# A change to a kernel

A Trainium2 kernel in raw Bass for eight cores. Each change is traced through the code before it is run; then its result is given, and at the end why.

## The inputs

From the reference program:

~~~python
kernel_name = 'mk_seq_postln_d1_jaxref_1024_9dcb24'
def setup_inputs(seed: int = 0):
    np.random.seed(seed)
    _w = jnp.asarray
    def _L0_attn_setup():
        import jax, jax.numpy as jnp
        import numpy as np
        B, S, D = (4, 2048, 1024)
        key = jax.random.key(seed)
        k1, k2 = jax.random.split(key)
        x = jax.random.normal(k1, (B, S, D), dtype=jnp.float32)
        W = jax.random.normal(k2, (2 * D, D), dtype=jnp.float32) * 0.02
        return {'x': x, 'W': W}
    _L0_attn_in = _L0_attn_setup()
    def _L0_ffn_setup():
        import jax, jax.numpy as jnp
        import numpy as np
        DIM = 1024
        def _reference_tuple_inner(x, W_r, W_k, W_v, mu_r, mu_k):
            B, T, C = x.shape
            x_prev = jnp.concatenate([jnp.zeros((B, 1, C), x.dtype), x[:, :-1, :]], axis=1)
            xr = mu_r * x + (1.0 - mu_r) * x_prev
            xk = mu_k * x + (1.0 - mu_k) * x_prev
            r = jax.nn.sigmoid(jnp.einsum('btc,dc->btd', xr, W_r))
            k = jnp.einsum('btc,dc->btd', xk, W_k)
            k_act = jnp.square(jax.nn.relu(k))
            out = r * jnp.einsum('btc,dc->btd', k_act, W_v)
            new_state = x[:, -1, :]
            return (out, new_state)
        key = jax.random.key(seed)
        ks = jax.random.split(key, 6)
        B, T, C = (8, 2048, DIM)
        x = jax.random.normal(ks[0], (B, T, C), dtype=jnp.float32)
        s = 1.0 / np.sqrt(C)
        W_r = jax.random.uniform(ks[1], (C, C), jnp.float32, -s, s)
        W_k = jax.random.uniform(ks[2], (C, C), jnp.float32, -s, s)
        W_v = jax.random.uniform(ks[3], (C, C), jnp.float32, -s, s)
        mu_r = jax.random.uniform(ks[4], (C,), jnp.float32)
        mu_k = jax.random.uniform(ks[5], (C,), jnp.float32)
        return {'x': x, 'W_r': W_r, 'W_k': W_k, 'W_v': W_v, 'mu_r': mu_r, 'mu_k': mu_k}
    _L0_ffn_in = _L0_ffn_setup()
    _d = {
        "L0_attn_x": _L0_attn_in["x"],
        "L0_attn_W": _L0_attn_in["W"],
        "L0_ffn_W_r": _L0_ffn_in["W_r"],
        "L0_ffn_W_k": _L0_ffn_in["W_k"],
        "L0_ffn_W_v": _L0_ffn_in["W_v"],
        "L0_ffn_mu_r": _L0_ffn_in["mu_r"],
        "L0_ffn_mu_k": _L0_ffn_in["mu_k"],
    }
    _x0 = _d["L0_attn_x"]
    _d["L0_attn_x"] = jax.random.normal(jax.random.fold_in(jax.random.key(seed), 1), (8, 2048, 1024), dtype=_x0.dtype)
    del _x0
    return _d
~~~

## The kernel

This version passes the check below. Parts that the changes do not touch are left out, as marked.

~~~python
import contextlib
import itertools
import numpy as np
import concourse.bass as bass
import concourse.mybir as mybir
from concourse.bass_utils import run_bass_kernel_spmd
F32 = mybir.dt.float32
BF16 = mybir.dt.bfloat16
AF = mybir.ActivationFunctionType
ALU = mybir.AluOpType
AX = mybir.AxisListType
S, D = 2048, 1024
# ... lines 13 to 16 left out
KB = 1024
# ... lines 18 to 20 left out
ORDER = [15, 3, 14, 2, 13, 1, 0, 12, 11, 10, 9, 8, 7, 6, 5, 4]
LAST = ORDER[-1]
POS = {q: p for p, q in enumerate(ORDER)}
def build_program():
    nc = bass.Bass("TRN2", target_bir_lowering=False)
    def din(name, shape):
        return nc.dram_tensor(name, shape, F32, kind="ExternalInput").ap()
# ... lines 28 to 33 left out
    y_d = nc.dram_tensor("y", [S, D], F32, kind="ExternalOutput").ap()
    x1_d = nc.dram_tensor("x1", [S, D], F32, kind="Internal").ap()
    x1t_d = nc.dram_tensor("x1t", [D, S + 128], F32, kind="Internal").ap()
    wc_d = nc.dram_tensor("wc", [3, 2, 7, 512, 512], BF16, kind="Internal").ap()
# ... lines 38 to 44 stand in the diff
    def hilo(name, n, w, off):
        hi = at(name + "H", [128, n * w], BF16, off).rearrange("p (c w) -> p c w", w=w)
        lo = at(name + "L", [128, n * w], BF16, off + 2 * n * w).rearrange("p (c w) -> p c w", w=w)
        return hi, lo
# ... lines 49 to 52 left out
    XT = [hilo("XT0", 8, 512, oA), hilo("XT1", 8, 512, oB), hilo("XT2", 8, 512, oC), hilo("XT3", 8, 512, oE)]
# ... lines 54 to 57 left out
    STA = at("STA", [128, NST * 516], F32, oST)
    STG = [STA[:, i * 516:i * 516 + 513] for i in range(NST)]
    FOUR = [STA.rearrange("p (s w) -> p s w", w=516)[:, 0:4, 0:512],
            at("STB", [128, 2048], F32, oB + 16 * KB).rearrange("p (s w) -> p s w", w=512)]
    XS1 = at("XS1", [128, 4096], F32, oE + 16 * KB).rearrange("p (s w) -> p s w", w=512)
# ... lines 63 to 72 left out
    SBF = [at(f"SBF{e}", [128, 8192], BF16, o) for e, o in enumerate([oD, oG])]
    SB = [[tuple(b[:, p * 2048 + h * 1024:p * 2048 + (h + 1) * 1024].rearrange("p (m w) -> p m w", w=256)
                 for h in range(2)) for p in range(4)] for b in SBF]
    QSN = [at(f"QSN{i}", [128, 512], F32, oD + 16 * KB + i * 2 * KB) for i in range(3)]
    QOUT = [at(f"QOUT{i}", [128, 512], F32, o) for i, o in enumerate([oD + 22 * KB, oX, oX + 2 * KB])]
    QFIRST = [at(f"QFIRST{i}", [128, 512], F32, oE + i * 2 * KB) for i in range(8)]
    HL = [at(f"HL{i}", [128, 1024], BF16, oB + 24 * KB + i * 2 * KB).rearrange("p (h w) -> p h w", w=512)
# ... lines 80 to 86 left out
    Z = [at(f"Z{i}", [128, 1024], F32, oD + 12 * KB + i * 4 * KB) for i in range(2)]
# ... lines 88 to 91 left out
        return several(name, 7, w, off)
    UO_P = [[several(f"UOP{i}{h}", 3, 512, o + e * 3 * KB) for e, h in enumerate("HL")]
# ... lines 94 to 100 stand in the diff
        return u + 1 if u < EARLY else u - EARLY + 1
    WA = slots("WA", [oE + 16 * KB, oE + 24 * KB, oG + 8 * KB, oF + 8 * KB, oC, oF, oG])
    WB = slots("WB", [oA, oA + 8 * KB, oD + 16 * KB, oA + 24 * KB, oA + 16 * KB, oB + 24 * KB, oD + 8 * KB])
    W = [WA, WB, WA]
    AC = [[(seven(f"AC{b}{p}H", 256, o), seven(f"AC{b}{p}L", 256, o + 3584)) for p, o in enumerate(offs)]
# ... lines 106 to 114 left out
    IDN = at("IDN", [128, 128], F32, oM)
# ... lines 116 to 137 left out
    PS = [nc.alloc_psum_tensor(f"ps{i}", [128, 512], F32).ap() for i in range(8)]
    stack = contextlib.ExitStack()
    def sem(name):
        return stack.enter_context(nc.semaphore(name))
    ld_c = sem("ld_c")
    ld_x0 = [sem(f"ld_x0{i}") for i in range(2)]
    ld_h = [sem(f"ld_h{i}") for i in range(2)]
# ... lines 145 to 153 stand in the diff
    ld_w = [sem(f"ld_w{i}") for i in range(3)]
    ld_wg, ld_wm = sem("ld_wg"), sem("ld_wm")
    ld_t = [sem(f"ld_t{i}") for i in range(3)]
    ld_pt = [sem(f"ld_pt{i}") for i in range(5)]
    st_o = [sem(f"st_o{i}") for i in range(3)]
# ... lines 159 to 171 stand in the diff
    v_last = sem("v_last")
    v_rm, v_y, v_init = sem("v_rm"), sem("v_y"), sem("v_init")
    a_st, a_p, a_pt, a_exp, a_xt = sem("a_st"), sem("a_p"), sem("a_pt"), sem("a_exp"), sem("a_xt")
    a_w, a_mx, a_ac, a_u1, a_y = sem("a_w"), sem("a_mx"), sem("a_ac"), sem("a_u1"), sem("a_y")
    a_re, a_ka, a_sig = sem("a_re"), sem("a_ka"), sem("a_sig")
    a_sm, a_nm, a_sq = sem("a_sm"), sem("a_nm"), sem("a_sq")
    g_rs, g_nb, g_s, g_add = sem("g_rs"), sem("g_nb"), sem("g_s"), sem("g_add")
    g_step = sem("g_step")
# ... lines 180 to 182 left out
    CH = []
# ... lines 184 to 205 left out
    for n in range(len(CH)):
        i = ring_place(n)
        PLACE.append(i)
        OLD.append(last.get(i))
        last[i] = n
        times[i] = times.get(i, 0) + 1
        NTH.append(times[i])
    def landed(wait, n):
        wait(ld_st[PLACE[n]], 16 * NTH[n])
# ... lines 215 to 245 stand in the diff
            return [((0, 2), WY01[:, :, 0, p, :], WY01[:, :, 1, p, :]),
                    ((2, 3), WY[2][:, 0, p, :], WY[2][:, 1, p, :])]
        h, l = UO_P[uo_at(p)]
        return [((0, 3), h, l)]
    def sums_parts(k):
        kind, p = WU[k]
        if kind == "wv":
# ... lines 253 to 258 left out
    WPOS = (0, 1, 2, 3, 5, 6, 4)
    def k_sem(n):
        return n if n < 2 else n // 2 + 1
    def v_block(v):
        return 3 - v // 2
    PRODV = {1: ("11", 0), 2: ("12", 1), 3: (2, 2), 4: ("22", 6), 5: (3, 3), 6: (0, 4), 7: (1, 5)}
    ORDER_V = (1, 6, 7, 5, 2, 4, 3)
    GROUP = {1: 0, 2: 0, 6: 1, 7: 2, 5: 3, 3: 3, 4: 4}
    TIMES_V = (22, 11, 21, 12)
    def operand(t, p, what):
        if what == "11":
            return tuple(x[:, p, 0:256] for x in XT[t])
        if what == "12":
            return tuple(x[:, p + 4, 0:256] for x in XT[t])
# ... lines 273 to 278 stand in the diff
        return PS[vturn(v, k) % 8]
    def v_read(wait, turn):
        v, g = turn // 5, turn % 5
# ... lines 282 to 290 stand in the diff
        if t > 1:
            b = HL[m % 4]
            return b[:, 0, :], b[:, 1, :]
        w = slice(j * 512, (j + 1) * 512)
        return tuple(x[:, 2 * i + u, w] for x in V[t])
    def q_out(n):
        return QFIRST[n] if n < 8 else QOUT[1 + n % 2]
# ... lines 298 to 300 left out
        return sum(G(p) for p in ORDER[:POS[q]])
# ... lines 302 to 364 left out
        elif k in (6, 7, 5):
# ... lines 366 to 378 left out
    def pair_free(wait, x):
# ... lines 380 to 387 left out
        elif x > 0:
            wait(v_ac, 2 * x)
        else:
            wait(v_pt, first(8) + 3)
    def sync_program(sy):
        def load_pieces(u):
            if u < EARLY + 2:
                sy.wait_ge(pe_s, first(12) + 4)
            else:
                sy.wait_ge(v_w, ku(u) - 1)
            for k, d in enumerate(unit_of(u)):
                sy.dma_start(out=WS[u % 2][:, k, :], in_=d).then_inc(ld_u[u % 2], 16)
        def load(n):
            if OLD[n] is not None:
                old = CH[OLD[n]]
                if old[0] == "st":
                    sy.wait_ge(v_st, plain(OLD[n]))
# ... lines 405 to 411 stand in the diff
            n0, n1 = N[name]
            for n in range(n0 + a, n1 if b is None else n0 + b):
                load(n)
        def load_k(n):
            cc, h = CC[n // 2], n % 2
            sy.dma_start(out=WKS[n], in_=wk_d[cc * 128:(cc + 1) * 128, h * 512:(h + 1) * 512]).then_inc(ld_k[k_sem(n)], 16)
# ... lines 418 to 446 stand in the diff
                sy.dma_start(out=dst, in_=vs_d[t - 2, h, :, :]).then_inc(ld_v[t - 2], 16)
        def load_half(s, m, h, done):
            src = wc_d[s, h, WPOS[m], :, :].rearrange("(c p) w -> p c w", p=128)
            sy.dma_start(out=W[s][m][:, h], in_=src).then_inc(done, 16)
        def load_slot(s, m, done):
            for h in range(2):
                load_half(s, m, h, done)
# ... lines 454 to 464 left out
        def store_out(o):
            b, (i, j, u) = o // 8, QUARTERS[o % 8]
            t0 = tokens(2 * b) + i * 256
            if b < 4:
                sy.wait_ge(a_ka, o + 1)
                r0 = j * 512 + u * 256
                dst = ka_d[r0:r0 + 256, t0:t0 + 256].rearrange("(t p) s -> p t s", p=128)
                sy.dma_start(out=dst, in_=OUT[o % 3].rearrange("p (t s) -> p t s", s=256)).then_inc(st_o[o % 3], 16)
            else:
                sy.wait_ge(a_sig, o - 32 + 1)
                dst = r_d[t0 + u * 128:t0 + u * 128 + 128, j * 512:(j + 1) * 512]
# ... lines 476 to 498 left out
        for i, cc in enumerate(CC):
            sy.dma_start(out=FOUR[i // 4][:, i % 4, :], in_=x_rows(0, cc)).then_inc(ld_x0[i] if i < 2 else ld_k[i + 1], 16)
            load_k(2 * i)
            load_k(2 * i + 1)
        for p in range(4):
            for e in range(2):
                sy.dma_start(out=XS1[:, 2 * p + e, :], in_=x_rows(1, p + 4 * e)).then_inc(ld_h[p // 2], 16)
        sy.dma_start(out=IDN, in_=ident_d).then_inc(ld_c, 16)
# ... lines 507 to 530 stand in the diff
        def turn(q, g):
            k, w = first(q) + g, wid(q, g)
            sy.wait_ge(v_pt, k + 1)
            if OLDPT[k] is not None:
# ... lines 535 to 537 left out
        for q in ORDER:
# ... lines 539 to 550 left out
            elif q == 11:
                loads("xq1b", 1)
            elif q == 9:
# ... lines 554 to 556 left out
                load_unit(0)
# ... lines 558 to 579 stand in the diff
            s = b // 4
# ... lines 581 to 639 left out
    def gpsimd_program(gp):
# ... lines 641 to 691 left out
        def store_plain(u):
            gp.wait_ge(v_wp, ku(u) + 1)
            for h in range(2):
                gp.dma_start(out=wc_at(u, h, 0, 3), in_=UO_P[0][h]).then_inc(st_wp[0], 16)
        def store_sums(u):
# ... lines 697 to 734 stand in the diff
        for m, q in enumerate(ORDER):
            x = MIXES[after(q)] if after(q) in MIXES else None
            rstd(m)
            if q == LAST:
# ... lines 739 to 742 left out
            for i in range(2):
                gp.wait_ge(a_xt, 2 * m + i + 1)
                dst = x1t_d[i * 512:(i + 1) * 512, (q + 1) * 128:(q + 2) * 128].rearrange("(c p) s -> p c s", p=128)
                gp.dma_start(out=dst, in_=XTS[i].rearrange("p (c s) -> p c s", s=128)).then_inc(st_xt[i], 16)
# ... lines 747 to 769 left out
    def tensor_program(te):
# ... lines 771 to 778 left out
        for _ in range(15):
# ... lines 780 to 793 left out
        for i, cc in enumerate(CC):
            te.wait_ge(v_x, i + 1)
            te.wait_ge(v_k, 2 * i + 1)
            for j in range(8):
                if i == 0 and j < 4:
                    continue
                if j == 4:
                    te.wait_ge(v_k, 2 * i + 2)
                mm = triple(PS[j], wq_at(i, j), (x[0][:, cc, :], x[1][:, cc, :]), i == 0, i == 7)
                if i == 7:
                    mm.then_inc(pe_p, 1)
        for t in range(1, 4):
            x = XT[t]
            for j in range(8):
# ... lines 808 to 814 stand in the diff
            t, u = v_block(v), v % 2
            what, w = PRODV[k]
            ps, turn = vbank(v, k), vturn(v, k)
# ... lines 818 to 824 stand in the diff
                v_read(te.wait_ge, turn - 8)
            if v == 0 and k == 1:
# ... lines 827 to 841 stand in the diff
        def scores(blocks):
            for q, g in blocks:
                if (q, g) in ((15, 0), (11, 0), (7, 0), (3, 0)):
                    staged(N[{15: "xq3", 11: "xq2", 7: "xq1b", 3: "xq0"}[q]][1] - 1)
                x = XQ[q // 4]
                c = slice((q % 4) * 128, (q % 4 + 1) * 128)
# ... lines 848 to 854 left out
                for dc in range(NCH):
                    mm = triple(place(q, g), (x[0][:, dc, c], x[1][:, dc, c]),
# ... lines 857 to 970 left out
    def vector_program(ve):
# ... lines 972 to 976 left out
        def minus(out, high, full):
            return ve.scalar_tensor_tensor(out, high, -1.0, full, op0=ALU.mult, op1=ALU.add)
        def low_st(a, b):
            for n in range(a, b):
                hi, lo = CH[n][2:4]
                ve.wait_ge(a_st, plain(n))
                minus(lo, hi, STG[PLACE[n]][:, 0:512]).then_inc(v_st, 1)
# ... lines 984 to 990 left out
        def low_plain(k):
            ve.wait_ge(a_w, k + 1)
            for ab, hi, lo in plain_parts(k):
                ins = minus(lo, hi, span(pieces(k), ab))
            ins.then_inc(v_wp, 1)
        def t_sums(k):
            ve.wait_ge(a_w, k + 1)
            ve.wait_ge(v_wp, k + 1)
            b11, b21, b22, b12 = (pieces(k)[:, i, :] for i in range(4))
            ve.tensor_tensor(b11, b12, b11, op=ALU.subtract).then_inc(v_step, 1)
            ve.tensor_tensor(b12, b22, b12, op=ALU.subtract).then_inc(v_step, 1)
            done[0] += 2
            ve.wait_ge(v_step, done[0])
            step(ve.tensor_tensor(b22, b22, b11, op=ALU.subtract))
            ve.tensor_tensor(b21, b21, b22, op=ALU.subtract).then_inc(v_ts, 1)
        def low_sums(k):
            ve.wait_ge(a_t, k + 1)
            for ab, hi, lo in sums_parts(k):
                ins = minus(lo, hi, span(pieces(k), ab))
            ins.then_inc(v_w, 1)
# ... lines 1011 to 1023 stand in the diff
            done[0] += 2
            ve.wait_ge(v_step, done[0])
# ... lines 1026 to 1049 stand in the diff
            if v == 0 and o > 0:
# ... lines 1051 to 1059 stand in the diff
            ve.wait_ge(a_p, m + 1)
            minus(lo, hi, vbank(v, 2) if c == 11 else QOUT[(22, 21, 12).index(c)]).then_inc(v_p, 1)
# ... lines 1062 to 1064 left out
        for i in range(8):
            low_x0(i)
            low_k(2 * i)
            low_k(2 * i + 1)
            if i in (4, 6):
# ... lines 1070 to 1142 stand in the diff
        low_v(7, 12)
        low_st(*N["xq0"])
# ... lines 1145 to 1153 left out
        def low_p_t(q, g):
# ... lines 1155 to 1157 left out
            minus(h[:, w:2 * w], h[:, 0:w], prob(q, g)).then_inc(v_pt, 1)
# ... lines 1159 to 1210 left out
        for q in ORDER:
# ... lines 1212 to 1217 left out
            for i, (c, g) in enumerate(SCORES[q]):
                row_max(c, g)
                if i == 0:
                    low_probs(q, 2, 4)
                    if prev is not None:
                        normal(POS[prev], Z[POS[prev] % 2]).then_inc(v_x1, 1)
# ... lines 1224 to 1230 stand in the diff
                if i == 1 and q in UNIT_A:
                    low_sums(ku(UNIT_A[q]))
# ... lines 1233 to 1239 stand in the diff
                low_unit(MIXES[prev])
            if nxt is not None and not early:
                low_probs(nxt, 0, at_once(nxt))
            if q in CASTS:
                low_st(*CASTS[q])
# ... lines 1245 to 1251 left out
        def u2(n):
# ... lines 1253 to 1257 left out
        def u3(n):
# ... lines 1259 to 1348 left out
    def scalar_program(sc):
        def high_st(a, b):
            for n in range(a, b):
                landed(sc.wait_ge, n)
                sc.copy(CH[n][2], STG[PLACE[n]][:, 0:512]).then_inc(a_st, 1)
        def flat(t, a, b):
            return t[:, a:b, :].rearrange("p m w -> p (m w)")
        def high_k(n):
            i, h = n // 2, n % 2
            sc.wait_ge(ld_k[k_sem(n)], 16 if n < 2 else 32 if n < 4 else 48)
# ... lines 1359 to 1374 stand in the diff
        def high_t(k):
# ... lines 1376 to 1382 stand in the diff
            for ab, hi, lo in sums_parts(k):
                ins = sc.copy(hi, span(pieces(k), ab))
            ins.then_inc(a_t, 1)
        def high_x0(i):
            if i < 2:
                sc.wait_ge(ld_x0[i], 16)
# ... lines 1389 to 1412 stand in the diff
                sc.wait_ge(st_q[n % 2], 16 * (n // 2))
            sc.copy(q_out(n), PS[n % 8]).then_inc(a_q, 1)
        def q_store(n):
            sc.wait_ge(a_q, n + 1)
            t, j = n // 8, n % 8
            dst = q_d[j * 128:(j + 1) * 128, t * 512:(t + 1) * 512]
            sc.dma_start(out=dst, in_=q_out(n)).then_inc(st_q[n % 2], 16)
        def q_tiles(a, b):
            for n in range(a, b):
                q_evict(n)
# ... lines 1423 to 1454 stand in the diff
            high_x0(i)
            high_k(2 * i)
# ... lines 1457 to 1537 stand in the diff
            if g == 0:
                sc.wait_ge(v_negm, POS[q] + 1)
            p = there(q, g)
            if p is not None:
# ... lines 1542 to 1544 left out
        def high_p_t(q, g):
# ... lines 1546 to 1551 left out
            sc.copy(PH[PHI[k]][:, 0:w], prob(q, g)).then_inc(a_pt, 1)
# ... lines 1553 to 1742 left out
~~~

## The check

Each version is built for the chip and then run in the instruction-level simulator with its race detector on. The run must end, and the outputs must be finite and agree with the reference within bounds. A version can fail by a data race, a semaphore race, a deadlock, NaN or inf, wrong values, a read of memory that it has not written, or a refusal by the build. The simulator fills memory that was never written with NaN and refuses most reads of bytes that still belong to an earlier tile. The race detector takes semaphore waits and drains, with what follows from them, as order. Queue order serves between TensorE's matmuls and transposes, except in the row-tile case below; on another engine it does not order a compute instruction's write after an earlier compute instruction's read, whatever the distance. It also counts as data races, when nothing orders them, two engines on one PSUM bank and 32-partition quadrant, reads included; two matmuls from different row tiles of one tiling mode into one bank and quadrant; and two Pool instructions in which different Q7 cores both read or both write the same 16 partitions, the cores being counted from each operand's start partition. A wait on an engine's compute instruction covers its earlier compute instructions. Most reads of SBUF or PSUM bytes last written under another tensor's name are refused, padding included.

## Change 1, to the kernel above

~~~diff
--- before.py
+++ after.py
@@ -38,7 +38,7 @@
     ka_d = nc.dram_tensor("ka", [D, S], F32, kind="Internal").ap()
     r_d = nc.dram_tensor("r", [S, D], F32, kind="Internal").ap()
     q_d = nc.dram_tensor("q", [D, S], F32, kind="Internal").ap()
-    ss_d = nc.dram_tensor("ss", [3, 128, 8192], BF16, kind="Internal").ap()
+    s0_d = nc.dram_tensor("s0", [128, 8192], BF16, kind="Internal").ap()
     vs_d = nc.dram_tensor("vs", [2, 2, 128, 4096], BF16, kind="Internal").ap()
     def at(name, shape, dt, off):
         return nc.alloc_sbuf_tensor_at(name, shape, dt, offset=BASE + off, align_bytes=4).ap()
@@ -94,7 +94,7 @@
             for i, o in enumerate([oA + 16 * KB, oF])]
     UO_T = [[several(f"UOT{i}{h}", 4, 512, o + 6 * KB + e * 4 * KB) for e, h in enumerate("HL")]
             for i, o in enumerate([oA + 16 * KB, oF])]
-    EARLY = 8
+    EARLY = 7
     def uo_at(u):
         return 0 if u < EARLY else 1
     def nth_there(u):
@@ -145,9 +145,10 @@
     ld_f = [sem(f"ld_f{i}") for i in range(2)]
     ld_st = [sem(f"ld_st{i}") for i in range(NST)]
     ld_k = [sem(f"ld_k{i}") for i in range(9)]
-    ld_s, ld_v, ld_u = ([sem(f"{n}{i}") for i in range(2)] for n in ("ld_s", "ld_v", "ld_u"))
+    ld_v, ld_u = ([sem(f"{n}{i}") for i in range(2)] for n in ("ld_v", "ld_u"))
+    ld_s0, st_s0 = sem("ld_s0"), sem("st_s0")
     st_q = [sem(f"st_q{i}") for i in range(2)]
-    st_s, st_v = ([sem(f"{n}{i}") for i in range(2)] for n in ("st_s", "st_v"))
+    st_v = [sem(f"st_v{i}") for i in range(4)]
     ld_z, st_x1, st_xt = ([sem(f"{n}{i}") for i in range(2)] for n in ("ld_z", "st_x1", "st_xt"))
     st_zero = sem("st_zero")
     st_wp, st_wt = ([sem(f"{n}{i}") for i in range(2)] for n in ("st_wp", "st_wt"))
@@ -159,13 +160,12 @@
     ld_r, ld_x1, st_y = ([sem(f"{n}{i}") for i in range(NROW)] for n in ("ld_r", "ld_x1", "st_y"))
     pe_p, pe_s, pe_t, pe_pv = sem("pe_p"), sem("pe_s"), sem("pe_t"), sem("pe_pv")
     pe_m = {m: sem(f"pe_m{m}") for m in range(1, 8)}
-    pe_v = {m: sem(f"pe_v{m}") for m in range(1, 8)}
+    pe_v = sem("pe_v")
     v_step, v_st, v_p, v_pt = sem("v_step"), sem("v_st"), sem("v_p"), sem("v_pt")
     v_negm, v_z, v_var, v_x1 = sem("v_negm"), sem("v_z"), sem("v_var"), sem("v_x1")
     v_wp, v_ts, v_w, v_mx, v_ac = sem("v_wp"), sem("v_ts"), sem("v_w"), sem("v_mx"), sem("v_ac")
     v_k, v_x, v_xs, v_sl = sem("v_k"), sem("v_x"), sem("v_xs"), sem("v_sl")
-    vv_c = {k: sem(f"vv_c{k}") for k in (22, 21, 12)}
-    vv_u = {k: sem(f"vv_u{k}") for k in (2, 3)}
+    vv = sem("vv")
     a_k, a_x, a_t, a_s, a_q, av_u1 = sem("a_k"), sem("a_x"), sem("a_t"), sem("a_s"), sem("a_q"), sem("av_u1")
     v_c = {k: sem(f"v_c{k}") for k in (11, 22, 21, 12)}
     v_u = {k: sem(f"v_u{k}") for k in (2, 3, 4)}
@@ -215,31 +215,45 @@
     n_plain = list(itertools.accumulate(1 if c[0] == "st" else 0 for c in CH))
     def plain(n):
         return n_plain[n]
-    def half(name, a, b):
+    def half_of(name, a, b):
         return N[name][0] + a, N[name][0] + b
     CASTS = {12: N["xq1a"], 11: N["xq1b"]}
     MIXES = {ORDER[11 + x]: x for x in range(4)}
-    FOURS = [("x", 0), ("x", 2), ("x", 8), ("x", 10), ("wv", 0), ("x", 12), ("x", 14), ("wv", 1), ("wv", 2), ("u", 0),
-             ("wv", 3)] + [("u", u) for u in range(1, EARLY)]
-    WU = [f for f in FOURS if f[0] != "x"] + [("u", u) for u in range(EARLY, 12)]
-    UNIT_A = {11: 8, 10: 9, 9: 10, 8: 11}
+    FOURS = [("x", 0, 0, 0), ("x", 0, 1, 1), ("x", 2, 0, 0), ("x", 2, 1, 1), ("wv", 0, 0, 0), ("wv", 1, 0, 1),
+             ("wv", 2, 0, 0), ("x", 3, 0, 1), ("x", 3, 1, 0), ("wv", 3, 0, 1), ("u", 0, 0, 0), ("u", 1, 0, 1),
+             ("u", 2, 0, 0), ("u", 3, 0, 1), ("s", 2, 0, 0), ("s", 2, 1, 1), ("u", 4, 0, 0), ("s", 1, 0, 1),
+             ("s", 1, 1, 0), ("u", 5, 0, 1), ("u", 6, 0, 1)]
+    OLD4 = [max((m for m in range(n) if FOURS[m][3] == FOURS[n][3]), default=None) for n in range(len(FOURS))]
+    NTH4 = [sum(1 for m in range(2, n + 1) if FOURS[m][3] == FOURS[n][3]) for n in range(len(FOURS))]
+    WU = [f[0:2] for f in FOURS if f[0] in ("wv", "u")] + [("u", u) for u in range(EARLY, 12)]
+    UNIT_A = {11: 7, 10: 8, 9: 9, 8: 10, 7: 11}
     def ku(u):
         return WU.index(("u", u))
-    def four_landed(wait, f):
-        n = FOURS.index(f)
-        wait(ld_f[n % 2], 64 * (n // 2) if n > 1 else 64)
+    def four(kind, a, half=0):
+        return FOURS.index([f for f in FOURS if f[0:3] == (kind, a, half)][0])
+    def four_landed(wait, n):
+        wait(ld_f[FOURS[n][3]], 64 * NTH4[n])
     def pieces(k):
         kind, u = WU[k]
         if kind == "u" and u >= EARLY:
             return WS[u % 2]
-        return FOUR[FOURS.index(WU[k]) % 2]
-    def x_at(i):
-        if i // 4 == 1:
-            return XS1[:, i % 4 * 2:i % 4 * 2 + 2, :]
-        n = FOURS.index(("x", i // 2 * 2))
-        return FOUR[n % 2][:, i % 2 * 2:i % 2 * 2 + 2, :]
-    def x_done(i):
-        return i + 5
+        return FOUR[FOURS[four(kind, u)][3]]
+    def x_at(t, p, kind="x"):
+        if t == 1 and kind == "x":
+            return XS1[:, p * 2:p * 2 + 2, :]
+        n = four(kind, t, p // 2)
+        return FOUR[FOURS[n][3]][:, p % 2 * 2:p % 2 * 2 + 2, :]
+    def x_done(t, p):
+        return 2 * p + 2 if t == 0 else 8 + 4 * (t - 1) + p + 1
+    SORDER = [(0, "x"), (3, "x"), (2, "s"), (1, "s")]
+    def s_unit(i):
+        t, kind = SORDER[i // 4]
+        return t, i % 4, kind
+    def s_into(i):
+        t, p, _ = s_unit(i)
+        return SB[1 if t != 2 else 0][p]
+    def s_done(t, half):
+        return 4 * [q for q, _ in SORDER].index(t) + 2 * half + 2
     def plain_parts(k):
         kind, p = WU[k]
         if kind == "wv":
@@ -273,6 +287,11 @@
         if what == "22":
             return tuple(x[:, p + 4, 256:512] for x in XT[t])
         return tuple(s[:, what, :] for s in SB[t % 2][p])
+    def v_made(v, k):
+        return 7 * v + ORDER_V.index(k) + 1
+    SUMS_V = ("u2", "u3", 22, 21, 12)
+    def v_summed(v, what):
+        return 5 * v + SUMS_V.index(what) + 1
     def vturn(v, k):
         return 5 * v + GROUP[k]
     def vbank(v, k):
@@ -282,9 +301,9 @@
         if g == 0:
             wait(v_p, 4 * v + 2)
         elif g < 3:
-            wait(vv_u[g + 1], v + 1)
+            wait(vv, v_summed(v, f"u{g + 1}"))
         else:
-            wait(vv_c[{3: 12, 4: 21}[g]], v + 1)
+            wait(vv, v_summed(v, {3: 12, 4: 21}[g]))
     def v_into(m):
         v, c = m // 4, TIMES_V[m % 4]
         i, j, u, t = c // 10 - 1, c % 10 - 1, v % 2, v_block(v)
@@ -405,7 +424,7 @@
                 else:
                     sy.wait_ge(v_mx, old[2] + 1)
             elif PLACE[n] == 0:
-                sy.wait_ge(v_w, ku(6) + 1)
+                sy.wait_ge(v_sl, 16)
             dst = STG[PLACE[n]] if CH[n][0] == "m" else STG[PLACE[n]][:, 0:512]
             sy.dma_start(out=dst, in_=CH[n][1]).then_inc(ld_st[PLACE[n]], 16)
         def loads(name, a=0, b=None):
@@ -418,29 +437,23 @@
         def x_rows(t, c):
             return x0_d[c * 128:(c + 1) * 128, t * 512:(t + 1) * 512]
         def load_four(n):
-            kind, i = FOURS[n]
+            kind, i, half, q = FOURS[n]
             if n > 1:
-                kind0, i0 = FOURS[n - 2]
-                if kind0 == "x":
-                    sy.wait_ge(v_sl, i0 + 2)
+                kind0, i0, half0, _ = FOURS[OLD4[n]]
+                if kind0 == "x" and i0 == 2:
+                    sy.wait_ge(v_x, x_done(i0, 2 * half0 + 1))
+                elif kind0 in ("x", "s"):
+                    sy.wait_ge(v_sl, s_done(i0, half0))
                 else:
-                    sy.wait_ge(v_w, WU.index(FOURS[n - 2]) + 1)
-            if kind == "x":
-                src = [x_rows(i // 4, c) for x in (i, i + 1) for c in (x % 4, x % 4 + 4)]
+                    sy.wait_ge(v_w, WU.index((kind0, i0)) + 1)
+            if kind in ("x", "s"):
+                src = [x_rows(i, c) for p in (2 * half, 2 * half + 1) for c in (p, p + 4)]
             elif kind == "wv":
                 src = quarters(wv_d, i)
             else:
                 src = unit_of(i)
             for k, d in enumerate(src):
-                sy.dma_start(out=FOUR[n % 2][:, k, :], in_=d).then_inc(ld_f[n % 2], 16)
-        def load_sums(t):
-            if t == 2:
-                sy.wait_ge(pe_p, 32)
-            else:
-                sy.wait_ge(pe_v[3], 4 - 2 * t)
-            for e in range(2):
-                sy.wait_ge(st_s[e], 32 * (t + 1))
-            sy.dma_start(out=SBF[t % 2], in_=ss_d[t, :, :]).then_inc(ld_s[t % 2], 16)
+                sy.dma_start(out=FOUR[q][:, k, :], in_=d).then_inc(ld_f[q], 16)
         def load_v(t):
             for h in range(2):
                 dst = V[t][h].rearrange("p c w -> p (c w)")
@@ -507,24 +520,23 @@
         sy.dma_start(out=MASK, in_=mask_d).then_inc(ld_c, 16)
         sy.dma_start(out=MUR, in_=mur_d).then_inc(ld_c, 16)
         sy.dma_start(out=MUK, in_=muk_d).then_inc(ld_c, 16)
-        for n in range(2, 15):
+        for n in range(2, 19):
             load_four(n)
-        load_sums(2)
-        load_four(15)
-        load_four(16)
-        load_sums(1)
-        load_four(17)
         for i in range(2):
             sy.wait_ge(st_q[i], 16 * 16)
         loads("xq3", 0, 5)
-        load_sums(0)
+        load_four(19)
+        sy.wait_ge(st_s0, 64)
+        sy.wait_ge(pe_v, v_made(3, 3))
+        sy.dma_start(out=SBF[0], in_=s0_d).then_inc(ld_s0, 16)
+        load_four(20)
         loads("xq3", 5)
         loads("xq0", 0, 5)
-        for i in range(2):
-            sy.wait_ge(st_v[i], 128)
-        sy.wait_ge(pe_v[7], 8)
+        for i in range(4):
+            sy.wait_ge(st_v[i], 64)
+        sy.wait_ge(pe_v, v_made(7, 7))
         load_v(2)
-        sy.wait_ge(pe_v[2], 8)
+        sy.wait_ge(pe_v, v_made(7, 2))
         load_v(3)
         loads("xq0", 5)
         loads("xq2", 0, 5)
@@ -558,22 +570,23 @@
                 load_unit(1)
             elif q == 8:
                 load_slot(0, 0, ld_w[0])
+                load_slot(0, 4, ld_w[0])
             elif q == 7:
                 load_unit(2)
                 load_slot(0, 1, ld_w[0])
             elif q == 6:
                 load_unit(3)
-                load_slot(0, 4, ld_w[0])
                 sy.wait_ge(st_wp[1], 32 * nth_there(11))
                 sy.wait_ge(st_wt[1], 32 * nth_there(11))
                 load_slot(0, 5, ld_wm)
-                load_slot(0, 3, ld_wm)
             elif q == 5:
-                load_slot(0, 6, ld_wg)
-                load_slot(0, 2, ld_wg)
                 for i in range(2):
                     sy.wait_ge(st_xt[i], 16 * (POS[7] + 1))
                 load_unit(4)
+                load_slot(0, 3, ld_wm)
+            elif q == LAST:
+                load_slot(0, 6, ld_wg)
+                load_slot(0, 2, ld_wg)
         for x in (5, 6, 7):
             load_unit(x)
         for b in range(12):
@@ -697,38 +710,21 @@
             gp.wait_ge(v_w, ku(u) + 1)
             for h in range(2):
                 gp.dma_start(out=wc_at(u, h, 3, 7), in_=UO_T[0][h]).then_inc(st_wt[0], 16)
-        def store_s(i):
-            gp.wait_ge(v_sl, i + 1)
-            p = i % 4
-            gp.dma_start(out=ss_d[i // 4, :, p * 2048:(p + 1) * 2048],
-                         in_=SBF[1][:, p * 2048:(p + 1) * 2048]).then_inc(st_s[i % 2], 16)
-        def spill(m):
-            v, c = m // 4, TIMES_V[m % 4]
-            gp.wait_ge(v_p, m + 1)
-            c0 = (2 * (c // 10 - 1) + v % 2) * 1024 + (c % 10 - 1) * 512
-            dst = vs_d[v_block(v) - 2, :, :, c0:c0 + 512].rearrange("h p w -> p h w")
-            gp.dma_start(out=dst, in_=HL[m % 4]).then_inc(st_v[m % 2], 16)
+        def store_s0(p):
+            gp.wait_ge(v_sl, p + 1)
+            c = slice(p * 2048, (p + 1) * 2048)
+            gp.dma_start(out=s0_d[:, c], in_=SBF[1][:, c]).then_inc(st_s0, 16)
         gp.wait_ge(v_init, 1)
         for i in range(2):
             dst = x1t_d[i * 512:(i + 1) * 512, 0:128].rearrange("(c p) s -> p c s", p=128)
             gp.dma_start(out=dst, in_=ZERO.rearrange("p (c s) -> p c s", s=128)).then_inc(st_zero, 16)
         gp.wait_ge(v_init, 2)
-        for i in range(12):
-            store_s(i)
-        for u in range(3):
+        for p in range(4):
+            store_s0(p)
+        for u in range(EARLY):
             store_plain(u)
-            if u < 2:
-                store_sums(u)
-        store_sums(2)
-        for v in range(5):
-            if 0 < v < 5:
-                spill(4 * v - 1)
-            store_plain(3 + v)
-            store_sums(3 + v)
-            if v < 4:
-                for e in range(3):
-                    spill(4 * v + e)
-        gp.wait_ge(pe_v[3], 8)
+            store_sums(u)
+        gp.wait_ge(pe_v, v_made(7, 3))
         load_z(ORDER[0])
         gp.wait_ge(v_p, 32)
         load_z(ORDER[1])
@@ -808,7 +804,7 @@
                 te.wait_ge(a_q, 8 * (t - 1) + j + 1)
                 for i, cc in enumerate(CC):
                     if j == 0 and i % 2 == 0:
-                        te.wait_ge(v_x, x_done(4 * t + i // 2))
+                        te.wait_ge(v_x, x_done(t, i // 2))
                     mm = triple(PS[j], wq_at(i, j), (x[0][:, cc, :], x[1][:, cc, :]), i == 0, i == 7)
                 mm.then_inc(pe_p, 1)
         def product_v(v, k):
@@ -818,7 +814,7 @@
             if k == 2:
                 te.wait_ge(av_u1, v + 1)
             elif k == 3:
-                te.wait_ge(vv_c[22], v + 1)
+                te.wait_ge(vv, v_summed(v, 22))
             elif turn < 8:
                 te.wait_ge(a_q, 24 + turn + 1)
             else:
@@ -827,15 +823,18 @@
                 te.wait_ge(v_wp, WU.index(("wv", 3)) + 1)
             elif v == 0 and k == 6:
                 te.wait_ge(v_w, WU.index(("wv", 3)) + 1)
-                te.wait_ge(v_sl, 16)
+                te.wait_ge(v_sl, 8)
             elif u == 0 and k == 6:
-                te.wait_ge(ld_s[t % 2], 32 if t == 0 else 16)
+                if t > 0:
+                    te.wait_ge(v_sl, 12 if t == 2 else 16)
+                else:
+                    te.wait_ge(ld_s0, 16)
             c = slice(u * 128, (u + 1) * 128)
             for p in range(4):
                 a = operand(t, p, what)
                 mm = triple(ps, (a[0][:, c], a[1][:, c]), (WY[w][:, 0, p, :], WY[w][:, 1, p, :]),
                             p == 0 and k not in (2, 3), p == 3, k in (2, 3))
-            mm.then_inc(pe_v[k], 1)
+            mm.then_inc(pe_v, 1)
         for v in range(8):
             for k in ORDER_V:
                 product_v(v, k)
@@ -1011,13 +1010,17 @@
         def low_x0(i):
             ve.wait_ge(a_x, i + 1)
             minus(XT[0][1][:, CC[i], :], XT[0][0][:, CC[i], :], FOUR[i // 4][:, i % 4, :]).then_inc(v_x, 1)
-        def low_x(i):
-            hi, lo = (x.rearrange("p (e c) w -> p e c w", e=2)[:, :, i % 4, :] for x in XT[i // 4])
-            ve.wait_ge(a_x, x_done(i))
-            minus(lo, hi, x_at(i)).then_inc(v_x, 1)
+        def low_x(t, p):
+            hi, lo = (x.rearrange("p (e c) w -> p e c w", e=2)[:, :, p, :] for x in XT[t])
+            ve.wait_ge(a_x, x_done(t, p))
+            minus(lo, hi, x_at(t, p)).then_inc(v_x, 1)
         def s_sums(i):
-            ve.wait_ge(v_x, 2 * i + 2 if i < 4 else x_done(i))
-            x = x_at(i)
+            t, p, kind = s_unit(i)
+            x = x_at(t, p, kind)
+            if kind == "x":
+                ve.wait_ge(v_x, x_done(t, p))
+            else:
+                four_landed(ve.wait_ge, four(kind, t, p // 2))
             a11, a21, a12, a22 = x[:, 0, 0:256], x[:, 0, 256:512], x[:, 1, 0:256], x[:, 1, 256:512]
             ve.tensor_tensor(a22, a21, a22, op=ALU.add).then_inc(v_step, 1)
             ve.tensor_tensor(a21, a11, a21, op=ALU.subtract).then_inc(v_step, 1)
@@ -1026,24 +1029,22 @@
             step(ve.tensor_tensor(a11, a22, a11, op=ALU.subtract))
             ve.tensor_tensor(a12, a12, a11, op=ALU.subtract).then_inc(v_xs, 1)
         def low_s(i):
-            hi, lo = SB[1][i % 4]
+            hi, lo = s_into(i)
             ve.wait_ge(a_s, i + 1)
             minus(lo.rearrange("p (e m) w -> p e (m w)", e=2), hi.rearrange("p (e m) w -> p e (m w)", e=2),
-                  x_at(i)).then_inc(v_sl, 1)
+                  x_at(*s_unit(i))).then_inc(v_sl, 1)
         def add_v(out, a, ps, count):
             ve.tensor_tensor(out, a, ps, op=ALU.add).then_inc(count, 1)
         def vu2(v):
-            ve.wait_ge(pe_v[6], v + 1)
+            ve.wait_ge(pe_v, v_made(v, 6))
             ve.wait_ge(av_u1, v + 1)
             if v > 0:
-                ve.wait_ge(vv_c[12], v)
-            add_v(QSN[1], QSN[0], vbank(v, 6), vv_u[2])
+                ve.wait_ge(vv, v_summed(v - 1, 12))
+            add_v(QSN[1], QSN[0], vbank(v, 6), vv)
         def vu3(v):
-            ve.wait_ge(pe_v[7], v + 1)
-            ve.wait_ge(vv_u[2], v + 1)
-            if v > 0:
-                ve.wait_ge(vv_c[21], v)
-            add_v(QSN[2], QSN[1], vbank(v, 7), vv_u[3])
+            ve.wait_ge(pe_v, v_made(v, 7))
+            ve.wait_ge(vv, v_summed(v, "u2"))
+            add_v(QSN[2], QSN[1], vbank(v, 7), vv)
         def v_sum(v, c):
             k = {22: 5, 21: 4, 12: 3}[c]
             o = (22, 21, 12).index(c)
@@ -1051,9 +1052,9 @@
                 ve.wait_ge(st_q[o - 1], 16 * 16)
             elif v > 0:
                 ve.wait_ge(v_p, 4 * (v - 1) + TIMES_V.index(c) + 1)
-            ve.wait_ge(pe_v[k], v + 1)
-            ve.wait_ge(vv_u[3], v + 1)
-            add_v(QOUT[o], QSN[1 if c == 12 else 2], vbank(v, k), vv_c[c])
+            ve.wait_ge(pe_v, v_made(v, k))
+            ve.wait_ge(vv, v_summed(v, "u3"))
+            add_v(QOUT[o], QSN[1 if c == 12 else 2], vbank(v, k), vv)
         def low_v(v, c):
             m = 4 * v + TIMES_V.index(c)
             hi, lo = v_into(m)
@@ -1070,73 +1071,65 @@
                 low_s(i // 2 - 2)
             if i in (2, 4, 6):
                 s_sums(i // 2 - 1)
-        low_x(4)
-        low_x(5)
+        def weights(k):
+            low_plain(k)
+            t_sums(k)
+            low_sums(k)
+        low_x(1, 0)
+        low_x(1, 1)
         low_s(2)
-        low_x(6)
-        low_x(7)
         s_sums(3)
-        s_sums(4)
+        low_x(1, 2)
+        low_x(1, 3)
         low_s(3)
-        s_sums(5)
-        low_s(4)
-        s_sums(6)
-        low_s(5)
-        s_sums(7)
-        low_s(6)
-        low_x(8)
-        low_s(7)
-        low_x(9)
-        s_sums(8)
-        s_sums(9)
-        low_s(8)
-        low_x(10)
-        low_s(9)
-        low_x(11)
-        s_sums(10)
-        s_sums(11)
-        low_s(10)
-        low_plain(0)
-        low_s(11)
-        t_sums(0)
-        low_x(12)
-        low_sums(0)
-        low_x(13)
-        s_sums(12)
-        s_sums(13)
-        low_s(12)
-        low_x(14)
-        low_s(13)
-        low_x(15)
-        s_sums(14)
-        s_sums(15)
-        low_s(14)
-        low_plain(1)
-        low_s(15)
-        t_sums(1)
-        for k in range(2, 7):
-            low_plain(k)
-            low_sums(k - 1)
-            t_sums(k)
-        low_sums(6)
+        for p in range(4):
+            low_x(2, p)
+        for k in range(3):
+            weights(k)
+        for half in range(2):
+            low_x(3, 2 * half)
+            low_x(3, 2 * half + 1)
+            s_sums(4 + 2 * half)
+            s_sums(5 + 2 * half)
+            low_s(4 + 2 * half)
+            low_s(5 + 2 * half)
+        for k in range(3, 8):
+            weights(k)
+        for i in range(8, 12):
+            s_sums(i)
         for v in range(8):
-            k = ku(3 + v) if v < 5 else None
+            k = {1: ku(4), 4: ku(5), 5: ku(6)}.get(v)
+            i = {2: 12, 3: 14}.get(v)
             if v > 0:
                 low_v(v - 1, 12)
+            else:
+                low_s(8)
+                low_s(9)
             if k is not None:
                 low_plain(k)
+            if i is not None:
+                s_sums(i)
+                s_sums(i + 1)
+            vu2(v)
+            if k is not None:
                 t_sums(k)
-            vu2(v)
+            if i is not None:
+                low_s(i)
             vu3(v)
+            v_sum(v, 22)
+            if i is not None:
+                low_s(i + 1)
+            low_v(v, 22)
             if k is not None:
                 low_sums(k)
-            v_sum(v, 22)
-            low_v(v, 22)
-            if v == 6:
-                low_st(*half("xq3", 0, 4))
+            if v == 0:
+                low_s(10)
+                low_s(11)
+            elif v == 6:
+                low_st(*half_of("xq3", 0, 4))
             low_v(v, 11)
             if v == 6:
-                low_st(*half("xq3", 4, 8))
+                low_st(*half_of("xq3", 4, 8))
             v_sum(v, 21)
             low_v(v, 21)
             v_sum(v, 12)
@@ -1224,7 +1217,7 @@
                     if early:
                         low_probs(nxt, 0, 2)
                     if q == 13:
-                        low_st(*half("xq2", 0, 4))
+                        low_st(*half_of("xq2", 0, 4))
                     if q in UNIT_A:
                         low_plain(ku(UNIT_A[q]))
                         t_sums(ku(UNIT_A[q]))
@@ -1233,7 +1226,7 @@
                 if c in ended([(c, g)]):
                     neg_max(c)
             if q == 13:
-                low_st(*half("xq2", 4, 8))
+                low_st(*half_of("xq2", 4, 8))
             if q == LAST:
                 normal(POS[prev], Z[POS[prev] % 2]).then_inc(v_x1, 1)
             if prev in MIXES:
@@ -1359,16 +1352,14 @@
             sc.copy(WQ[i][0][:, h * 512:(h + 1) * 512], WKS[n]).then_inc(a_k, 1)
         def high_plain(k):
             kind, u = WU[k]
-            if k == 0:
-                sc.wait_ge(pe_p, 8)
-            elif u == EARLY:
+            if kind == "u" and u == EARLY:
                 sc.wait_ge(pe_pv, first(12) + 4)
-            elif kind == "u":
+            elif kind == "u" and nth_there(u) > 1:
                 sc.wait_ge(st_wp[uo_at(u)], 32 * (nth_there(u) - 1))
             if kind == "u" and u >= EARLY:
                 sc.wait_ge(ld_u[u % 2], 64 * ((u - EARLY) // 2 + 1))
             else:
-                four_landed(sc.wait_ge, WU[k])
+                four_landed(sc.wait_ge, four(kind, u))
             for ab, hi, lo in plain_parts(k):
                 ins = sc.copy(hi, span(pieces(k), ab))
             ins.then_inc(a_w, 1)
@@ -1376,7 +1367,8 @@
             kind, u = WU[k]
             if k == 0:
                 sc.wait_ge(st_zero, 32)
-                sc.wait_ge(v_sl, 8)
+                sc.wait_ge(pe_p, 8)
+                sc.wait_ge(v_x, x_done(1, 3))
             elif kind == "u" and nth_there(u) > 1:
                 sc.wait_ge(st_wt[uo_at(u)], 32 * (nth_there(u) - 1))
             sc.wait_ge(v_ts, k + 1)
@@ -1389,24 +1381,28 @@
             else:
                 sc.wait_ge(ld_k[i + 1], 48)
             sc.copy(XT[0][0][:, CC[i], :], FOUR[i // 4][:, i % 4, :]).then_inc(a_x, 1)
-        def high_x(i):
-            if i < 8:
-                sc.wait_ge(ld_h[i % 4 // 2], 64)
-            else:
-                four_landed(sc.wait_ge, ("x", i // 2 * 2))
-            if i == 8:
-                sc.wait_ge(pe_p, 8)
-            elif i == 12:
+        def high_x(t, p):
+            if t == 1:
+                sc.wait_ge(ld_h[p // 2], 64)
+            else:
+                four_landed(sc.wait_ge, four("x", t, p // 2))
+            if t == 2 and p == 0:
+                sc.wait_ge(v_k, 16)
+            elif t == 3 and p == 0:
                 for e in range(2):
                     sc.wait_ge(st_q[e], 64)
-            hi = XT[i // 4][0].rearrange("p (e c) w -> p e c w", e=2)[:, :, i % 4, :]
-            sc.copy(hi, x_at(i)).then_inc(a_x, 1)
+            hi = XT[t][0].rearrange("p (e c) w -> p e c w", e=2)[:, :, p, :]
+            sc.copy(hi, x_at(t, p)).then_inc(a_x, 1)
         def high_s(i):
+            if i == 4:
+                sc.wait_ge(st_s0, 64)
+            elif i == 8:
+                sc.wait_ge(pe_p, 32)
+            elif i == 12:
+                sc.wait_ge(pe_v, v_made(1, 3))
             sc.wait_ge(v_xs, i + 1)
-            if i > 3:
-                sc.wait_ge(st_s[i % 2], 16 * min(i // 2, 6))
-            hi = SB[1][i % 4][0].rearrange("p (e m) w -> p e (m w)", e=2)
-            sc.copy(hi, x_at(i)).then_inc(a_s, 1)
+            hi = s_into(i)[0].rearrange("p (e m) w -> p e (m w)", e=2)
+            sc.copy(hi, x_at(*s_unit(i))).then_inc(a_s, 1)
         def q_evict(n):
             sc.wait_ge(pe_p, n + 1)
             if n >= 10:
@@ -1423,32 +1419,37 @@
             for n in range(a, b):
                 q_store(n)
         def copy_vu1(v):
-            sc.wait_ge(pe_v[1], v + 1)
+            sc.wait_ge(pe_v, v_made(v, 1))
             if v > 0:
-                sc.wait_ge(vv_u[2], v)
-            else:
-                sc.wait_ge(pe_p, 32)
+                sc.wait_ge(vv, v_summed(v - 1, "u2"))
             sc.copy(QSN[0], vbank(v, 1)).then_inc(av_u1, 1)
         def high_v(v, c):
             m = 4 * v + TIMES_V.index(c)
             if 4 <= m < 16:
-                sc.wait_ge(st_v[m % 2], 16 * (m // 2))
+                sc.wait_ge(st_v[m % 4], 16 * (m // 4))
             elif m == 0:
                 sc.wait_ge(pe_p, 32)
             elif m == 16:
-                for i in range(2):
-                    sc.wait_ge(st_v[i], 128)
-                sc.wait_ge(v_w, ku(7) + 1)
+                for i in range(4):
+                    sc.wait_ge(st_v[i], 64)
             elif m == 24:
                 sc.wait_ge(st_wp[0], 32 * EARLY)
                 sc.wait_ge(st_wt[0], 32 * EARLY)
             if c == 11:
-                sc.wait_ge(pe_v[2], v + 1)
+                sc.wait_ge(pe_v, v_made(v, 2))
                 src = vbank(v, 2)
             else:
-                sc.wait_ge(vv_c[c], v + 1)
+                sc.wait_ge(vv, v_summed(v, c))
                 src = QOUT[(22, 21, 12).index(c)]
             sc.copy(v_into(m)[0], src).then_inc(a_p, 1)
+        def spill(m):
+            if m < 0 or m > 15:
+                return
+            v, c = m // 4, TIMES_V[m % 4]
+            sc.wait_ge(v_p, m + 1)
+            c0 = (2 * (c // 10 - 1) + v % 2) * 1024 + (c % 10 - 1) * 512
+            dst = vs_d[v_block(v) - 2, :, :, c0:c0 + 512].rearrange("h p w -> p h w")
+            sc.dma_start(out=dst, in_=HL[m % 4]).then_inc(st_v[m % 4], 16)
         sc.wait_ge(v_init, 2)
         sc.copy(SM[0], NEGH)
         for i in range(8):
@@ -1457,81 +1458,75 @@
             high_k(2 * i + 1)
             if i in (3, 5):
                 high_s(i // 2 - 1)
-        high_x(4)
-        high_x(5)
+        high_x(1, 0)
+        high_x(1, 1)
         high_s(2)
-        high_x(6)
-        high_x(7)
+        high_x(1, 2)
+        high_x(1, 3)
+        high_s(3)
         q_tiles(0, 8)
-        high_s(3)
+        for p in range(4):
+            high_x(2, p)
+        def weights(k):
+            high_plain(k)
+            high_t(k)
+        weights(0)
+        q_tiles(8, 10)
+        weights(1)
+        q_tiles(10, 13)
+        weights(2)
+        q_tiles(13, 15)
+        high_x(3, 0)
+        high_x(3, 1)
         high_s(4)
         high_s(5)
+        high_x(3, 2)
+        high_x(3, 3)
         high_s(6)
-        high_x(8)
         high_s(7)
-        high_x(9)
-        q_tiles(8, 10)
-        high_s(8)
-        high_s(9)
-        high_x(10)
-        high_x(11)
-        q_tiles(10, 12)
-        high_s(10)
-        high_s(11)
-        high_plain(0)
-        q_tiles(12, 14)
-        high_x(12)
-        high_t(0)
-        high_x(13)
-        q_tiles(14, 16)
-        high_s(12)
-        high_s(13)
-        high_x(14)
-        high_x(15)
-        q_tiles(16, 18)
-        high_s(14)
-        high_s(15)
-        high_plain(1)
-        q_tiles(18, 19)
-        high_plain(2)
-        high_t(1)
-        q_tiles(19, 20)
-        high_plain(3)
-        high_t(2)
-        q_tiles(20, 22)
-        high_plain(4)
-        high_t(3)
-        q_tiles(22, 24)
-        high_plain(5)
-        high_t(4)
-        q_tiles(24, 26)
-        high_plain(6)
-        high_t(5)
-        q_tiles(26, 28)
-        high_t(6)
+        q_tiles(15, 17)
+        weights(3)
+        q_tiles(17, 19)
+        weights(4)
+        q_tiles(19, 21)
+        weights(5)
+        q_tiles(21, 23)
+        weights(6)
+        q_tiles(23, 25)
+        weights(7)
+        q_tiles(25, 32)
         for v in range(8):
-            k = ku(3 + v) if v < 5 else None
+            k = {1: ku(4), 4: ku(5), 5: ku(6)}.get(v)
+            i = {2: 12, 3: 14}.get(v)
             if v > 0:
                 high_v(v - 1, 12)
-            else:
-                q_tiles(28, 30)
+                spill(4 * v - 2)
+            else:
+                high_s(8)
+                high_s(9)
+            copy_vu1(v)
             if k is not None:
                 high_plain(k)
+                high_t(k)
+            if i is not None:
+                high_s(i)
+                high_s(i + 1)
+            spill(4 * v - 1)
+            high_v(v, 22)
             if v == 0:
-                q_tiles(30, 32)
-            copy_vu1(v)
-            if k is not None:
-                high_t(k)
-            high_v(v, 22)
+                high_s(10)
+                high_s(11)
+            elif v == 6:
+                sc.wait_ge(pe_v, v_made(5, 3))
+                high_st(*half_of("xq3", 0, 4))
+            high_v(v, 11)
+            spill(4 * v)
             if v == 6:
-                sc.wait_ge(pe_v[3], 6)
-                high_st(*half("xq3", 0, 4))
-            high_v(v, 11)
-            if v == 6:
-                high_st(*half("xq3", 4, 8))
+                high_st(*half_of("xq3", 4, 8))
             high_v(v, 21)
+            spill(4 * v + 1)
         high_v(7, 12)
-        sc.wait_ge(pe_v[4], 8)
+        sc.wait_ge(pe_v, v_made(7, 4))
         high_st(*N["xq0"])
         def expo(q, g):
             w = wid(q, g)
~~~

### Trace

1. Hunks in order.
- DRAM `ss` (three blocks) becomes `s0` (one).
- `EARLY` 8 to 7.
- Semaphores: `ld_s`/`st_s` become `ld_s0`/`st_s0`; `st_v` grows to 4; `pe_v[k]` and `vv_c`/`vv_u` merge into `pe_v` and `vv`.
- `FOURS` gains a buffer index per entry, which `OLD4`, `NTH4` and `x_at` use; `UNIT_A`, `x_done`, `SORDER`, `s_into`, `s_done`, `v_made` and `v_summed` are changed or new.
- Sync: the ring's first wait, `load_four`, the reload of `SBF[0]`, the order of the `load_slot` calls.
- Pool: `store_s0` replaces `store_s`; the spills leave Pool.
- Tensor: waits on `v_sl`, `ld_s0`, `vv`; one `pe_v`.
- Vector: new order of casts, sums and weights.
- Scalar: waits of `high_plain`, `high_t`, `high_x`, `high_s`; spills issued here; new `q_tiles` ranges.

2. `FOURS` by index and buffer: 0 x0h0/0, 1 x0h1/1, 2 x2h0/0, 3 x2h1/1, 4 wv0/0, 5 wv1/1, 6 wv2/0, 7 x3h0/1, 8 x3h1/0, 9 wv3/1, 10-13 u0-u3 alternating 0/1, 14 s2h0/0, 15 s2h1/1, 16 u4/0, 17 s1h0/1, 18 s1h1/0, 19 u5/1, 20 u6/1. `OLD4` is n-2 up to 19, and `OLD4[20]` = 19. `NTH4` gives 1 at n=2, 5 at n=10, 9 at 18 and 19, 10 at 20. Each load raises `ld_f[q]` by 64, so `64 * NTH4[n]` is the total at that load. This closes.

3. Does `load_four` overwrite a buffer still in use? n=2 waits `v_sl` 2 and n=3 waits 4, the x0 sums. n=4 waits `v_x` at `x_done(2, 1)` = 14 and n=5 waits 16; the Vector order gives 8 from `low_x0`, 9-12 for t=1, 13-16 for t=2. n=9 waits `v_sl` 6, n=10 waits 8 (t=3 is second in `SORDER`). n=16 waits 10, n=17 waits 12, n=18 waits `v_w` 9 (u4 has index 8), n=19 waits 14, n=20 waits `v_w` 10. Every wait names the last reader of the old contents.

4. The ring's first load waits `v_sl` 16, the end of s1h1 in `FOUR[0]`. The choice of places is left out; with place 0 taken first, the later ones issue behind that wait on the same queue. Nothing printed contradicts this.

5. The sums buffers. Units 0-3 (t=0) go to `SB[1]` and are stored; `high_s(4)` waits `st_s0` 64, four stores of 16, before t=3 overwrites. Units 8-11 go to `SB[0]` after `pe_p` 32. Units 12-15 (t=1) return to `SB[1]` after `v_made(1, 3)` = 14, all products of v=0 and v=1 (t=3). Sync reloads t=0 into `SBF[0]` after `v_made(3, 3)` = 28, all t=2 products. `operand` reads `SB[t % 2]`: 1, 0, 1, 0 for t = 3, 2, 1, 0. Tensor waits 8, 12 and 16 on `v_sl`, then `ld_s0` 16. These agree.

6. `pe_v` and `vv`. Tensor emits `ORDER_V` per v, so `v_made` counts one engine's issue order; the Trainium skill's TensorE page says matmuls complete in program order. `SUMS_V` is u2, u3, 22, 21, 12, and the Vector loop issues `vu2`, `vu3`, `v_sum` 22, 21, 12 in that order. The indices match.

7. Does the removed `pe_p` 8 wait of `high_plain(0)` matter? `q_tiles(0, 8)` precedes it on Scalar, and `q_evict(7)` waits `pe_p` 8. The wv0 buffer lands only after `v_x` 14, so the reads of `XS1` by `low_x(1, 3)` are over too. The wait removed from `copy_vu1(0)` is similarly covered by `high_s(8)`, which waits `pe_p` 32 earlier on Scalar.

8. Spills: m uses `HL[m % 4]` and `st_v[m % 4]`. Four stores per semaphore give 64. `high_v` waits `16 * (m // 4)` before reuse, which at m=4 is 16, the store of m=0. Spill 3 is issued as `spill(4 * v - 1)` at v=1, before `high_v(1, 12)` (m=7), which needs it. This closes.

9. The new tile ranges on Scalar are `q_tiles(0, 8)`, `(8, 10)`, `(10, 13)`, `(13, 15)`, `(15, 17)`, up to `(25, 32)`. The body is two loops: `for n in range(a, b): q_evict(n)`, then `for n in range(a, b): q_store(n)`. All evictions of a range thus precede all of its stores. `q_evict` for n >= 10 has `sc.wait_ge(st_q[n % 2], 16 * (n // 2))`, because `q_out(n)` is `QOUT[1 + n % 2]`, only two buffers. Can a range of three complete?

10. By hand. After `(0, 8)`, stores 0, 2, 4, 6 bring `st_q[0]` to 64, as do the odd ones for `st_q[1]`. `(8, 10)`: evictions 8 and 9 have no such wait; their stores bring each semaphore to 80. `(10, 13)`: `q_evict(10)` waits `st_q[0]` >= 80, met. `q_evict(11)` waits `st_q[1]` >= 16*5 = 80, met. `q_evict(12)` waits `st_q[0]` >= 16*6 = 96. The missing 16 must come from `q_store(10)`, which stands after `q_evict(12)` in the same Scalar program, in the second loop.

11. Could anything else raise `st_q[0]`? The increment printed is `.then_inc(st_q[n % 2], 16)` in `q_store`, issued by Scalar. Sync and Vector wait for 16*16 = 256, exactly the sixteen even stores, so the counting leaves room for no other source. Increments in lines left out would break that count. Scalar therefore stops at 80 against 96.

12. Were such ranges safe before? The old calls beyond n=8 were all one or two tiles long, so each eviction's buffer had been stored by an earlier call. The three-tile range breaks that, and `(25, 32)` would also, at n=27: it needs store 25, which is issued later in the same call.

13. What follows from the stop: `weights(2)` comes after it on Scalar, so `a_w` stays at 2, Vector halts in `low_plain(2)`, and `v_w` stops at 2. Sync then waits in `load_four(8)` for `v_w` 3. Tensor waits for `a_q` and later data. No engine can release Scalar. No race or bad value shows up in the steps before this point.

14. Weighing. Buffer rotation, sums placement and the merged counters close. The one fault is the wait of `q_evict(12)` on a store that the same queue issues after it; it holds on every schedule, early in the run. The forecast is a hang.

Verdict before the run: it deadlocks (chance of passing: 3 in 100).

### Result

The version deadlocked.

~~~text
DeadlockException: Deadlock detected!
simulate(): machine quiescent with 5 timeline(s) still parked — deadlock:
  Core 0: ACT waits for an instruction of its own.
  Core 0: ACT is stuck at I-10972 (EventSemaphore, just before kernel.py:1410): st_q0 (Sem127) is 80 and must be >= 96. ACT I-10975 (DMACopy, kernel.py:1415) would add 16, but comes 3 instructions after this wait, on the same engine; 10 more instructions would add to it.
  Core 0: DVE is stuck at I-8640 (EventSemaphore, just before kernel.py:977): a_w (Sem230) is 2 and must be >= 3. ACT I-10982 (TensorCopy, kernel.py:1364) would add 1, but comes 10 instructions after I-10972, where ACT is stuck; 13 more instructions would add to it.
  Core 0: PL is stuck at I-1100 (EventSemaphore, just before kernel.py:708): v_wp (Sem198) is 2 and must be >= 5. DVE I-8642 (TensorScalarPtr, kernel.py:977) would add 1, but comes 2 instructions after I-8640, where DVE is stuck; 13 more instructions would add to it.
  Core 0: SP is stuck at I-307 (EventSemaphore, just before kernel.py:456): v_w (Sem200) is 2 and must be >= 3. DVE I-8653 (TensorScalarPtr, kernel.py:977) would add 1, but comes 13 instructions after I-8640, where DVE is stuck; 13 more instructions would add to it.
  Core 0: PE is stuck at I-2427 (EventSemaphore, just before kernel.py:768): a_q (Sem212) is 12 and must be >= 13. ACT I-10973 (TensorCopy, kernel.py:1410) would add 1, but comes 1 instruction after I-10972, where ACT is stuck; 19 more instructions would add to it.
~~~

## Trying a fix

Steps 9 to 12 found it: ACT waits for `st_q0` 96 at line 1410, in `q_evict(12)`, and holds 80; the missing 16 is the DMA at line 1415, `q_store(10)`, three instructions later. Storing each tile directly after its eviction also cures `q_tiles(25, 32)`, whatever the range.

~~~diff
--- before.py
+++ after.py
@@ -1417,5 +1417,4 @@
             for n in range(a, b):
                 q_evict(n)
-            for n in range(a, b):
                 q_store(n)
         def copy_vu1(v):
~~~

`q_evict(n)` now waits only for stores issued before it, and the totals stay 256 per semaphore. The deadlock may have hidden a second fault: the change drops the `v_w` wait at m == 16, while u5 and u6 still use `FOUR[1]` at v = 4 and 5. `V[1]` likely lies over that buffer, its placement being left out; then a race or an overwritten tile shows. This risk outweighs the rest. Chance of passing: 35 in 100.

The patched version failed with a data race.

~~~text
RaceCondition: Single-core race (core 0)
WRITE(V1H_53) without proper synchronization with prior op READ(STB_68) which is Activation instruction #181, but this WRITE is only synchronized with Activation instructions through #180.
Prior Instruction I-11246 : ACT TensorCopy out=[dt.bfloat16@UOT0H_146_set:[[2048, 128], [1, 2048]]] in=[dt.float32@STB_68_set:[[2048, 128], [1, 2048]]]  update:S[a_t]++1
Current Instruction I-11254 : ACT TensorCopy out=[dt.bfloat16@V1H_53_set+2560:[[4096, 128], [1, 512]]] in=[dt.float32@QOUT0_111_set:[[512, 128], [1, 512]]]  update:S[a_p]++1
~~~

### A second try, on top of the first

The first try's cause was right: the deadlock is gone and a race that it hid now shows. ACT instruction #181 on `a_t` reads `STB`, which is `FOUR[1]`; the later write of `V1H` comes from `QOUT[0]`, so it is `high_v(4, 22)`, m = 16. At v = 4 `high_t(ku(5))` copies u5 out of `FOUR[1]`. The change dropped the `v_w` wait at m == 16 and, with `FOURS`, left u5 and u6 in that buffer at v = 4 and 5. Restoring a wait would deadlock, as u6 comes at v = 5. Both units must stay out of `STB`. `FOUR[0]` serves, but it is part of `STA`, so the ring may start only after `v_w` reaches `ku(6) + 1`, and Sync must issue `load_four(20)` before it.

~~~diff
--- before.py
+++ after.py
@@ -223,5 +223,5 @@
              ("wv", 2, 0, 0), ("x", 3, 0, 1), ("x", 3, 1, 0), ("wv", 3, 0, 1), ("u", 0, 0, 0), ("u", 1, 0, 1),
              ("u", 2, 0, 0), ("u", 3, 0, 1), ("s", 2, 0, 0), ("s", 2, 1, 1), ("u", 4, 0, 0), ("s", 1, 0, 1),
-             ("s", 1, 1, 0), ("u", 5, 0, 1), ("u", 6, 0, 1)]
+             ("s", 1, 1, 0), ("u", 5, 0, 0), ("u", 6, 0, 0)]
     OLD4 = [max((m for m in range(n) if FOURS[m][3] == FOURS[n][3]), default=None) for n in range(len(FOURS))]
     NTH4 = [sum(1 for m in range(2, n + 1) if FOURS[m][3] == FOURS[n][3]) for n in range(len(FOURS))]
@@ -425,5 +425,5 @@
                     sy.wait_ge(v_mx, old[2] + 1)
             elif PLACE[n] == 0:
-                sy.wait_ge(v_sl, 16)
+                sy.wait_ge(v_w, ku(6) + 1)
             dst = STG[PLACE[n]] if CH[n][0] == "m" else STG[PLACE[n]][:, 0:512]
             sy.dma_start(out=dst, in_=CH[n][1]).then_inc(ld_st[PLACE[n]], 16)
@@ -523,7 +523,4 @@
         for n in range(2, 19):
             load_four(n)
-        for i in range(2):
-            sy.wait_ge(st_q[i], 16 * 16)
-        loads("xq3", 0, 5)
         load_four(19)
         sy.wait_ge(st_s0, 64)
@@ -531,4 +528,7 @@
         sy.dma_start(out=SBF[0], in_=s0_d).then_inc(ld_s0, 16)
         load_four(20)
+        for i in range(2):
+            sy.wait_ge(st_q[i], 16 * 16)
+        loads("xq3", 0, 5)
         loads("xq3", 5)
         loads("xq0", 0, 5)
~~~

`STB` is last used by units 12 and 13 at v = 2, and `vv` orders that before m = 16. `OLD4` makes loads 19 and 20 wait for `v_sl` 16 and `v_w` 10; `NTH4` becomes 10 and 11 on `ld_f[0]`. The ring starts after u6 at v = 5, before its casts at v = 6, so no wait turns circular. Left are the left-out ring places and the moved `load_slot` calls; no run has reached these calls yet. Chance of passing: 68 in 100.

The patched version passed the check.

The run confirms both patches together, in the simulator only, not on a chip; no run tested the second patch's hunks alone. The first patch's run had already got past tile 27. Both faults are cured. Given up are the copy of a range's next tile ahead of the previous tile's store on Scalar, and the ring's earlier start: it now waits for u6 as well as for the s sums. The first forecast's placing of `V[1]` rested on left-out lines; the race message bore it out.

## Why change 1 failed

The rule for the deadlock comes from the code and the message: an engine's program cannot pass a wait whose count needs an increment that the same program issues later. Before the change each range from tile 8 on held at most two tiles, as many as the buffers. A chip would hang too (not run); the Trainium skill's page on debugging hangs lists unsatisfiable semaphore waits as a cause.

The second fault's rule is that a buffer may be rewritten only after its last reader has finished, and by the check's rules queue order on Scalar does not put a write after an earlier read. Before the change two things kept the first write of `V[1]` after the last use of `FOUR[1]`: `high_v` waited for `v_w` at m == 16, and Vector ran u7's `low_sums` at v = 4 before `v_sum(v, 22)`, whose count that cast also awaited. The change dropped the first and moved `low_sums` behind `low_v(v, 22)`. Nor would ordering that one read have been enough, since u6 was still to be loaded into the same buffer.

The trace in hindsight. The forecast of a hang was right, and steps 10 and 11 decided it; the message's 10 further adders agree with the even stores 12 to 30. Steps 9 to 11 and 13 hold as far as the message reaches. Step 14 calls this wait the one fault, and the second run refutes that. The change also drops `sc.wait_ge(v_w, ku(7) + 1)` from `high_v` at `m == 16`, which steps 1 and 7 pass over, while u5 and u6 go through `FOUR[1]` at v = 4 and 5. Step 3 followed the loads into that buffer but not the writes of `V` over it. The lines that place `V` are left out, so the trace could only have suspected this; the removed wait was the printed sign. The patched version passed with step 4's ring wait replaced and u5 and u6 in the other buffer, so it bears out steps 5, 6 and 8, and of step 3 only the loads up to 18. Step 12's second stop, at tile 27, was never reached by the failing run, but follows from the same arithmetic.

To carry over. When a change regroups calls to a helper that issues all its evictions before all its stores on one engine, compare each group's length with the number of buffers, and check that the increment each wait needs is issued before that wait. When it also drops a wait before a write, find what still uses those bytes in the new order.
